# A change to a kernel

A Trainium2 kernel in raw Bass. Each change is traced through the code before it is run; then its result is given, and at the end why.

## The reference

~~~python
import numpy as np
import jax
import jax.numpy as jnp
def _softmax(x, axis=-1):
    return jax.nn.softmax(x, axis=axis)
def _gelu(x):
    return jax.nn.gelu(x, approximate=True)
def _silu(x):
    return jax.nn.silu(x)
def _sigmoid(x):
    return jax.nn.sigmoid(x)
def _layernorm(x, axis=-1, eps=1e-05):
    m = jnp.mean(x, axis=axis, keepdims=True)
    v = jnp.var(x, axis=axis, keepdims=True)
    return (x - m) / jnp.sqrt(v + eps)
def _scatter_add(tgt, idx, src, axis=0):
    return tgt.at[idx].add(src)
def _segment_sum(src, seg, n):
    return jax.ops.segment_sum(src, seg, n)
kernel_name = 'mk_gnn_resnorm_d1_gnn_r8_930787'
def setup_inputs(seed: int=0):
    np.random.seed(seed)
    _w = jnp.asarray
    def _rec_inputs():
        import jax
        import jax.numpy as jnp
        _gk = jax.random.key(seed)
        x = -0.0003713 + 1 * jax.random.normal(jax.random.fold_in(_gk, 1), (6250, 128), jnp.float32)
        _s = jax.random.randint(jax.random.fold_in(_gk, 2), (100000,), 0, 6250, jnp.int32)
        _d = jax.random.randint(jax.random.fold_in(_gk, 3), (100000,), 0, 6250, jnp.int32)
        _loop = jnp.arange(6250, dtype=jnp.int32)
        src = jnp.concatenate([_s, _d, _loop])
        dst = jnp.concatenate([_d, _s, _loop])
        _o = jnp.argsort(dst, stable=True)
        src = src[_o]
        dst = dst[_o]
        edge_attr_128 = 0.000189758 + 1.00013 * jax.random.normal(jax.random.fold_in(_gk, 11), (206250, 128), jnp.float32)
        return (x, src, dst, edge_attr_128)
    x, src, dst, edge_attr_128 = _rec_inputs()
    def _L0_gnn_setup():
        import jax, jax.numpy as jnp
        import numpy as np
        EPS = 1e-05
        key = jax.random.key(seed)
        ks = jax.random.split(key, 10)
        N, E, D = (12500, 50000, 128)
        H = 2 * D
        x = jax.random.normal(ks[0], (N, D), dtype=jnp.float32)
        edge_index = jax.random.randint(ks[1], (2, E), 0, N, dtype=jnp.int64)
        edge_attr = jax.random.normal(ks[2], (E, D), dtype=jnp.float32)
        s = 1.0 / np.sqrt(D)
        W1 = jax.random.uniform(ks[3], (D, H), jnp.float32, -s, s)
        b1 = jnp.zeros((H,), jnp.float32)
        W2 = jax.random.uniform(ks[4], (H, D), jnp.float32, -1.0 / np.sqrt(H), 1.0 / np.sqrt(H))
        b2 = jnp.zeros((D,), jnp.float32)
        ln_w = jnp.ones((D,), jnp.float32)
        ln_b = jnp.zeros((D,), jnp.float32)
        gn_w = jnp.ones((D,), jnp.float32)
        gn_b = jnp.zeros((D,), jnp.float32)
        gn_ms = jnp.ones((D,), jnp.float32)
        return {'x': x, 'edge_index': edge_index, 'edge_attr': edge_attr, 'W1': W1, 'b1': b1, 'W2': W2, 'b2': b2, 'ln_w': ln_w, 'ln_b': ln_b, 'gn_w': gn_w, 'gn_b': gn_b, 'gn_ms': gn_ms}
    _L0_gnn_all = _L0_gnn_setup()
    _L0_gnn_in = {k: v for k, v in _L0_gnn_all.items() if k in ('W1', 'b1', 'W2', 'b2', 'ln_w', 'ln_b', 'gn_w', 'gn_b', 'gn_ms')}
    del _L0_gnn_all
    return {'x': x, 'src': src, 'dst': dst, 'edge_attr_128': edge_attr_128, 'L0_gnn_W1': _L0_gnn_in['W1'], 'L0_gnn_b1': _L0_gnn_in['b1'], 'L0_gnn_W2': _L0_gnn_in['W2'], 'L0_gnn_b2': _L0_gnn_in['b2'], 'L0_gnn_ln_w': _L0_gnn_in['ln_w'], 'L0_gnn_ln_b': _L0_gnn_in['ln_b'], 'L0_gnn_gn_w': _L0_gnn_in['gn_w'], 'L0_gnn_gn_b': _L0_gnn_in['gn_b'], 'L0_gnn_gn_ms': _L0_gnn_in['gn_ms']}
def reference(x, src, dst, edge_attr_128, L0_gnn_W1, L0_gnn_b1, L0_gnn_W2, L0_gnn_b2, L0_gnn_ln_w, L0_gnn_ln_b, L0_gnn_gn_w, L0_gnn_gn_b, L0_gnn_gn_ms):
    import jax
    import jax.numpy as jnp
    def _L0_gnn_ref(x, edge_index, edge_attr, W1, b1, W2, b2, ln_w, ln_b, gn_w, gn_b, gn_ms):
        import jax, jax.numpy as jnp
        import numpy as np
        EPS = 1e-05
        N = x.shape[0]
        src, dst = (edge_index[0], edge_index[1])
        msg = x[src] + edge_attr
        agg = jax.ops.segment_sum(msg, dst, num_segments=N)
        h = jax.nn.relu(agg @ W1 + b1) @ W2 + b2
        mu = jnp.mean(h)
        var = jnp.mean((h - mu) ** 2)
        h = (h - mu) * jax.lax.rsqrt(var + EPS) * ln_w + ln_b
        mean = jnp.mean(h, axis=0)
        sub = h - gn_ms * mean
        gvar = jnp.mean(sub ** 2, axis=0)
        h = sub * jax.lax.rsqrt(gvar + EPS) * gn_w + gn_b
        h = jax.nn.gelu(h)
        return h + x
    edge_index = jnp.stack([src, dst])
    x = _layernorm(x + _L0_gnn_ref(x, edge_index, edge_attr_128, L0_gnn_W1, L0_gnn_b1, L0_gnn_W2, L0_gnn_b2, L0_gnn_ln_w, L0_gnn_ln_b, L0_gnn_gn_w, L0_gnn_gn_b, L0_gnn_gn_ms), axis=-1)
    return x
_drawn_inputs = setup_inputs
def setup_inputs(seed=0):
    import zlib
    import numpy as np
    out = dict(_drawn_inputs(seed))
    spreads = {'L0_gnn_b1': (0.0, 0.8),
     'L0_gnn_b2': (0.0, 0.8),
     'L0_gnn_ln_w': (1.0, 0.6),
     'L0_gnn_ln_b': (0.0, 0.8),
     'L0_gnn_gn_w': (1.0, 0.2),
     'L0_gnn_gn_b': (0.0, 0.1),
     'L0_gnn_gn_ms': (1.0, 0.2)}
    factors = {}
    for name, (base, spread) in spreads.items():
        noise = np.random.default_rng([zlib.crc32(name.encode()), seed]).standard_normal(out[name].shape)
        drawn = base * np.exp(spread * noise) if base else spread * noise
        out[name] = jnp.asarray(drawn.astype(out[name].dtype))
    for name, factor in factors.items():
        out[name] = (out[name] * factor).astype(out[name].dtype)
    return out
~~~

## The kernel

This version passes the check below. Parts that the changes do not touch are left out, as marked.

~~~python
from contextlib import ExitStack
import concourse.bass as bass
from concourse import mybir
ALU = mybir.AluOpType
ACT = mybir.ActivationFunctionType
F32 = mybir.dt.float32
F32R = mybir.dt.float32r
BF16 = mybir.dt.bfloat16
I32 = mybir.dt.int32
I16 = mybir.dt.int16
AX_X = mybir.AxisListType.X
P = 128
EPS = 1e-5
SUBS = 4
PER = 6
SUB = P * PER
GROUP = SUBS * SUB
WINDOW = P // SUBS
SPREAD = P
HALF = SUBS * PER // 2
HALVES = 4
# ... lines 22 to 27 left out
G_WINDOW = 72
G_HALF = G_TILES // 2
PAIR = 2
STRIDE = 16
CHUNK = 250
PAIRS = CHUNK // PAIR
# ... lines 34 to 39 left out
MARKED = 3
# ... lines 41 to 44 left out
RING = 4
# ... lines 46 to 48 left out
LEAD = 4
PER_PAIR = 5
# ... lines 51 to 60 left out
TURNS_AT = ({16: 0, 24: 1}, {12: 2, 20: 3})
KEYS_COPY_AT = 20
COVER_AT = 4
LAST_TURN_Q = 10
PIECES = ((0, 4), (4, 14), (14, 25))
SEARCH = 11
# ... lines 67 to 75 stand in the diff
    H = W1.shape[1]
    HC = H // P
# ... lines 78 to 83 stand in the diff
    G_GROUPS = G_FULL + 1
    CHUNKS = N // CHUNK
    PAIRED = CHUNKS // 2
    EVEN = GROUPS // 32 * 32
    assert D == P and 0 < REST < SUB and REST_P * PER == REST and GROUPS <= 96 and FULL == LEAD + PAIRED * PER_PAIR + GPC + 1
    assert G_REST_E > G_HALF and EVEN < FULL
    assert CHUNKS * CHUNK == N and len(EDGES_OF) == BATCHES + 1 and CHUNKS % 2 == 1 and LEAD == HPC and PIECES[-1][1] == CHUNKS
    PASSES = -(-N // G_WINDOW)
    NT = -(-N // P)
    LAST = N - (NT - 1) * P
    BLOCKS = (NT - 1) // BLOCK
    assert NT % PIECE == 0
    assert BLOCKS * BLOCK == NT - 1 and BLOCKS % 2 == 0
    KEYS = PAIR * NT
# ... lines 98 to 103 left out
    NPAIR = N // PAIR
    ROWS = E // STRIDE + 1
    LISTED = (ROWS - 1) * STRIDE + P
    assert N <= 1 << DST_SHIFT and 0 < LISTED - E <= P and LISTED % STRIDE == 0 and (ET * SPAN + P) // STRIDE < ROWS and STRIDE == 1 << 4
    listed = nc.dram_tensor("listed", (LISTED,), I32, kind="Internal").ap()
    listed_rows = bass.AP(listed.tensor, 0, [[STRIDE, LISTED // STRIDE], [1, STRIDE]])
    with ExitStack() as ctx:
        def sb(name, shape, dt=F32):
            return ctx.enter_context(nc.sbuf_tensor(name, shape, dt))
        def psum(name, shape, dt=F32):
            return ctx.enter_context(nc.psum_tensor(name, shape, dt))
        def sem(name):
            return ctx.enter_context(nc.semaphore(name))
        edges = sb("edges", [P, HALVES, HALF * D])
        onehot = sb("onehot", [P, PLACES, HALF * WINDOW])
        counts_at = -(-nc.sbuf_base // 32) * 32
        counts = sb("counts", [P, NT, CHUNK + AHEAD_N], F32R)
# ... lines 121 to 123 left out
        x_hi = sb("x_hi", [P, NT, D], F32R)
        x_lo = sb("x_lo", [P, NT, D], F32R)
        LW = P * BP
        KW = KEYS * BP
        pool_m = sb("pool_m", [P, max(2 * NT * D, MARKED * (LW + KW))], BF16)
# ... lines 129 to 132 left out
        x_raw = pool_m[:, 0:2 * NT * D].bitcast(F32)
        xs = x_raw.rearrange("p (t d) -> p t d", d=D)
        behind = pool_m[:, 2 * NT * D:MARKED * (LW + KW)]
        first_below = behind[:, 0:SETS * PIECES[0][1] * PAIRS].rearrange("p (s v) -> p s v", s=SETS)
        behind_f = behind.bitcast(F32)
        lnstats = behind_f[:, 0:6 * NT].rearrange("p (t s) -> p t s", s=6)
# ... lines 139 to 144 stand in the diff
        agg = sb("agg", [P, N + SPREAD])
        h = agg[:, 0:N]
        rows_i = agg[:, 0:GROUP].bitcast(I32)
        rows_f = agg[:, 0:GROUP]
        src_rows = agg[:, GROUP:2 * GROUP].bitcast(I32)
        dst_cols = sb("dst_cols", [P, GROUPS, SUBS * PER], BF16)
# ... lines 151 to 156 left out
        g_edges = edges[:, :, :].rearrange("p s e -> p (s e)")[:, 0:4 * G_HALF * D].rearrange("p (s e) -> p s e", s=4)
        g_onehot = onehot[:, :, :].rearrange("p s e -> p (s e)")[:, 0:2 * G_HALF * G_WINDOW].rearrange(
            "p (s e) -> p s e", s=2)
        hidden = onehot[:, :, :].rearrange("p s e -> p (s e)")[:, 0:2 * HC * CHUNK].rearrange(
            "p (u k n) -> p u k n", u=2, k=HC)
        gelu = behind_f[:, 10 * NT + 6 * CHUNKS:10 * NT + 6 * CHUNKS + 2 * BLOCK * P].rearrange("p (u n) -> p u n", u=2)
        after_gelu = 10 * NT + 6 * CHUNKS + 2 * BLOCK * P
        w1 = behind_f[:, after_gelu:after_gelu + H]
        w2 = behind_f[:, after_gelu + H:after_gelu + H + HC * D].rearrange("p (k d) -> p k d", k=HC)
        b1c = sb("b1c", [P, HC])
        par = sb("par", [P, 6])
        B2, LNW, LNB, GNW, GNB, GNM = range(6)
# ... lines 169 to 197 left out
        ident = sb("ident", [P, P])
# ... lines 199 to 206 left out
        mv = sb("mv", [P, 2])
        st = sb("st", [P, 24])
# ... lines 209 to 217 left out
        hps = [banks[2], banks[3]]
        ys = [banks[i] for i in (4, 5, 7, 0, 1, 2, 3)]
        twice = counts[:, 0, 0:P]
# ... lines 221 to 243 left out
        tail_loaded = sem("tail_loaded")
# ... lines 245 to 291 left out
        h_summed = sem("h_summed")
        h_ready = sem("h_ready")
        h_stats = sem("h_stats")
        norm = sem("norm")
        mean_in = sem("mean_in")
        mean_summed = sem("mean_summed")
        affine_ready = sem("affine_ready")
        act_ready = sem("act_ready")
        out_turned = sem("out_turned")
# ... lines 301 to 306 stand in the diff
        scales_ready = sem("scales_ready")
        out_ready = sem("out_ready")
        act_out_ready = sem("act_out_ready")
        out_stored = sem("out_stored")
        HP = PER // 2 * D
        edge_full = edge_attr[0:FULL * GROUP, :].rearrange("(g s p e) d -> g p s (e d)", s=SUBS, p=P, e=PER)
        edge_rest = edge_attr[FULL * GROUP:E, :].rearrange("(p e) d -> p (e d)", e=PER)
        dst_full = dst[0:FULL * GROUP].rearrange("(g e) -> g e", e=GROUP)
        dst_rest = dst[FULL * GROUP:E].rearrange("(a e) -> a e", a=1)
        src_full = src[0:FULL * GROUP].rearrange("(g e) -> g e", e=GROUP)
        src_rest = src[FULL * GROUP:E].rearrange("(a e) -> a e", a=1)
        G_HD = G_HALF * D
# ... lines 319 to 325 left out
        def load_g_rest(eng, loaded):
            for k in range(2):
                more = min(G_HALF, G_REST_E - k * G_HALF) * D
# ... lines 329 to 333 left out
        def _(sp):
            sp.dma_start(rows_i[0:EVEN, :], dst_full[0:EVEN, :]).then_inc(dst_loaded, 16)
            sp.wait_ge(rows_padded, 2)
            sp.dma_start(rows_i[EVEN:FULL, :], dst_full[EVEN:FULL, :]).then_inc(dst_loaded, 16)
            sp.dma_start(rows_i[FULL:GROUPS, 0:REST], dst_rest).then_inc(dst_loaded, 16)
            sp.wait_ge(src_loaded, 48)
            sp.wait_ge(rows_padded, 3)
            sp.dma_start(x_raw[:, 0:(NT - 1) * D].rearrange("p (t d) -> p t d", d=D),
                         x[0:(NT - 1) * P, :].rearrange("(t p) d -> p t d", p=P)).then_inc(x_loaded, 16)
            sp.dma_start(x_raw[0:LAST, (NT - 1) * D:NT * D], x[(NT - 1) * P:N, :]).then_inc(x_loaded, 16)
            def load(g, k, u, free):
                sp.wait_ge(halves_free, free)
                sp.dma_start(edges[:, u, :].rearrange("p (s e) -> p s e", s=SUBS), edge_full[g, :, :, k * HP:(k + 1) * HP]
# ... lines 347 to 352 left out
                load(i // 2, i % 2, i % HALVES, i + 1)
            with sp.Fori(0, PAIRED) as p:
                load_pair(p, 2 * PER_PAIR)
            load_pair(PAIRED, HPC)
            for k in range(2):
# ... lines 358 to 364 stand in the diff
            sp.dma_start(w1[:, :], W1).then_inc(weights_loaded, 16)
            sp.dma_start(w2[:, :, :], W2.rearrange("(c p) d -> p c d", p=P)).then_inc(weights_loaded, 16)
            for c in range(HC):
                sp.dma_start(b1c[:, c:c + 1], column(b1[c * P:(c + 1) * P])).then_inc(weights_loaded, 16)
            def general(n):
                sp.wait_ge(slots_clear, n + 1)
                sp.sem_inc(passes_begun, 1)
            def load_group(g, n):
                general(n)
                for k in range(2):
                    sp.dma_start(g_edges[:, k, :], g_full[g, :, k * G_HD:(k + 1) * G_HD]).then_inc(group_loaded, 16)
                for to, a in ((edge_dst, dst), (edge_src, src)):
                    v = a[0:G_FULL * G_GROUP].rearrange("(g p j) -> g p j", p=P, j=G_TILES)
                    sp.dma_start(to[:, :], v[g, :, :]).then_inc(group_loaded, 16)
                for _ in range(4):
                    sp.sem_inc(group_loaded, 16)
            sp.wait_ge(mode_ready, 1)
            with sp.If(sp.value_load(flag_i[0:1, 0:1], min_val=0, max_val=1) > 0):
                with sp.Fori(0, PASSES) as w:
                    with sp.Fori(0, G_FULL) as g:
                        load_group(g, w * G_GROUPS + g)
                    general(w * G_GROUPS + G_FULL)
                    load_g_rest(sp, group_loaded)
                    for to, a in ((edge_dst, dst), (edge_src, src)):
                        whole = a[g_rest0:g_rest0 + G_REST_P * G_TILES].rearrange("(p j) -> p j", j=G_TILES)
# ... lines 390 to 403 stand in the diff
                      allow_small_or_imprecise_dtypes=True)
            pool.iota(prow_i[:, :], [[0, 1]], base=0, channel_multiplier=1)
            pool.iota(pair_i[:, :], [[PAIR * PAIRS, CHUNKS + 3]], base=0, channel_multiplier=PAIR)
            pool.memset(ones_b[:, :], 1.0).then_inc(consts_ready, 1)
            for a, b in PIECES:
                at, to = a * PAIRS, b * PAIRS if b < CHUNKS else NPAIR + 7
                pool.iota(pair_row[:, at:to], [[1, to - at]], base=at, channel_multiplier=0,
# ... lines 411 to 432 left out
            with pool.Fori(1, CHUNKS + 2) as c:
                gather_begins(c)
                gather_near(c)
            gather_begins(CHUNKS + 2)
            pool.wait_ge(begins_loaded, (CHUNKS + 3) * 16)
            pool.memset(ones, 1.0).then_inc(ones_ready, 1)
            pool.wait_ge(mode_ready, 1)
            with pool.If(pool.value_load(flag_i[0:1, 0:1], min_val=0, max_val=1) > 0):
                with pool.Fori(0, PASSES * G_GROUPS) as n:
                    pool.wait_ge(group_loaded, (n + 1) * 128)
                    pool.sem_inc(gathers_begun, 1)
                    for j in range(G_TILES):
                        pool.indirect_dma_start(g_edges[:, 2 + j // G_HALF, (j % G_HALF) * D:(j % G_HALF + 1) * D], None, x,
# ... lines 446 to 456 stand in the diff
            act.dma_start(src_rows[EVEN:FULL, :], src_full[EVEN:FULL, :]).then_inc(src_loaded, 16)
            act.dma_start(src_rows[FULL:GROUPS, 0:REST], src_rest).then_inc(src_loaded, 16)
            act.wait_ge(rows_padded, 1)
            whole = (SETS - 1) * P
            with nc.allow_non_contiguous_dma("a word of each tile"):
# ... lines 462 to 476 left out
            listed_full = listed[0:FULL * GROUP].rearrange("(g e) -> g e", e=GROUP)
            act.dma_start(listed_full[0:EVEN, :], src_rows[0:EVEN, :]).then_inc(listed_stored, 16)
            act.dma_start(listed_full[EVEN:FULL, :], src_rows[EVEN:FULL, :]).then_inc(listed_stored, 16)
            act.dma_start(listed[FULL * GROUP:E].rearrange("(a e) -> a e", a=1), src_rows[FULL:GROUPS, 0:REST]
# ... lines 481 to 492 left out
            def copy_keys(c):
                act.wait_ge(marks_ready, c * BATCHES)
                act.wait_ge(keys_turned, c + 1)
                for at, to in ((LO0, turned_lo), (KEY0, turned_key)):
                    nc.scalar.copy(to[:, 0:PAIRS], turn_ps[:, at:at + PAIRS]).then_inc(keys_ready, 1)
# ... lines 498 to 546 left out
            copy_sums(FULL, 1)
# ... lines 548 to 553 left out
            def relu(u, count):
                act.wait_ge(z_ready, count)
                for c in range(HC):
                    nc.scalar.activation(hidden[:, u, c, :], zps[u][:, c, 0:CHUNK], ACT.Relu,
                                         bias=b1c[:, c:c + 1]).then_inc(hidden_ready, 1)
            with act.Fori(0, CHUNKS // 2) as it:
                for u in range(2):
                    relu(u, it * 2 + (u + 1))
            relu(0, CHUNKS)
            act.wait_ge(affine_ready, 1)
            def scale_block(k):
                act.wait_ge(scales_ready, 1 + max(i for i, (a, b) in enumerate(PARTS) if a <= k))
                for t in range(BLOCK):
                    at = k * BLOCK + t
                    nc.scalar.activation(xs[:, at, :], ys[k % RINGED][:, t * P:(t + 1) * P], ACT.Identity,
                                         scale=rstd[:, at:at + 1], bias=lnshift[:, at:at + 1]).then_inc(act_out_ready, 1)
            for k in range(BLOCKS + 1):
                width = BLOCK * P if k < BLOCKS else LAST
                if k >= 2:
# ... lines 573 to 582 stand in the diff
                a, b = PIECES[piece]
                for i in range(SETS):
                    n = piece * SETS + i
                    if piece == 0:
                        pe.wait_ge(below_ready, i + 1)
                    else:
                        pe.wait_ge(signs_ready, n + 1 - SETS)
                    for c in range(a, b):
                        of = first_below[:, i] if piece == 0 else below[:, n - SETS]
                        last = nc.tensor.matmul(tile_ps[0:PAIRS, c:c + 1], of[:, (c - a) * PAIRS:(c - a + 1) * PAIRS],
                                                ones_b[:, :], start=(n == 0 and c == 0), stop=(i == SETS - 1),
                                                skip_group_check=True)
                    last.then_inc(below_used, 1)
# ... lines 596 to 600 left out
            nc.tensor.matmul(sps[:, 0:GROUPS], first_wide[0:GROUPS, :, :].rearrange("g s w -> g (s w)"),
                             ident[0:GROUPS, 0:GROUPS], start=True, stop=True, skip_group_check=True)
            nc.tensor.matmul(sps[0:1, P:P + GROUPS], first_of[0:GROUPS, 0:1], ident[0:GROUPS, 0:GROUPS],
                             start=False, stop=True, skip_group_check=True).then_inc(base_summed, 1)
            rows = rows_f.rearrange("g (s p e) -> g s p e", s=SUBS, e=PER)
            for t in range(SUBS * PER):
                k, s, j = t // HALF, t % HALF // (PER // 2), t % (PER // 2)
                last = nc.tensor.transpose(banks[t // PER][:, t % PER * GROUPS:(t % PER + 1) * GROUPS],
                                           rows[0:GROUPS, s, :, k * (PER // 2) + j], ident[0:GROUPS, 0:GROUPS])
                if t % PER == PER - 1:
                    last.then_inc(turned, 1)
            def sum_half(u, s, k, subs=SUBS):
                oh = onehot[:, u % PLACES, :].rearrange("p (j w) -> p j w", w=WINDOW)
                for j in range(PER // 2):
                    for b in range(subs):
                        t = b * (PER // 2) + j
                        last = nc.tensor.matmul(eps[s][b * WINDOW:(b + 1) * WINDOW, :], oh[:, t, :],
                                                edges[:, u, t * D:(t + 1) * D], start=(k == 0 and j == 0),
                                                stop=(k == 1 and j == PER // 2 - 1), skip_group_check=True)
                last.then_inc(halves_free, 1)
            def begin_half(g, k, loaded, count, after=False):
                pe.wait_ge(onehot_ready, g * 2 + (k + 1))
                if k == 0:
                    pe.wait_ge(edges_added, g + (2 if after else 1))
                pe.wait_ge(loaded, count)
# ... lines 626 to 638 left out
            def turn_keys(c):
                pe.wait_ge(keys_made, c + 1)
                for at, rows in ((LO0, lo_f), (KEY0, node_f)):
                    last = nc.tensor.transpose(turn_ps[:, at:at + PAIRS], rows[0:PAIRS, :], ident[0:PAIRS, 0:PAIRS])
                last.then_inc(keys_turned, 1)
# ... lines 644 to 648 left out
            def count_bank(c, k):
# ... lines 650 to 652 left out
                if k >= RING:
                    if k - RING in KEPT:
                        pe.wait_ge(banks_kept, c * len(KEPT) + (KEPT.index(k - RING) + 1))
                    else:
                        pe.wait_ge(banks_free, c * (BANKS - len(KEPT)) + (k + 1 - RING - sum(j < k - RING for j in KEPT)))
                for i in range(BANK):
# ... lines 659 to 661 left out
                    last = nc.tensor.matmul(cps[k % RING][:, i * KEYS:(i + 1) * KEYS],
# ... lines 663 to 665 left out
                                            skip_group_check=True)
                last.then_inc(banks_done, 1)
            def finish_edges(q):
                if q in (4, 8):
                    k = (4, 8).index(q)
                    begin_half(FULL - 1, k, edge_loaded[k], 16 * (GPC + USES[k] * PAIRED + 2))
# ... lines 672 to 682 stand in the diff
                    pe.wait_ge(cover_in, 1)
                    pe.wait_ge(keys_ready, 2 * CHUNKS)
                    nc.tensor.matmul(turn_ps[:, 0:TURNS + 2], ones, st[:, COVER:COVER + TURNS + 2], start=True, stop=True
                                     ).then_inc(cover_summed, 1)
            def count_chunk(c, p, odd, halves, more=True):
                first = p * PER_PAIR + LEAD
                for k in range(COUNTED, BANKS):
                    count_bank(c, k)
                    if k in HALVES_AT[:halves]:
                        i = HALVES_AT.index(k) + odd * PER_PAIR
                        j, u = i // 2, SLOT[i]
                        begin_half(first + j, i % 2, edge_loaded[u],
                                   p * (16 * USES[u]) + 16 * (GPC + i // HALVES + 1), after=(j == 0))
                        sum_half(u, j % GPC, i % 2)
                    if k in TURNS_AT[odd]:
                        j = TURNS_AT[odd][k]
                        turn_sums(first + j, j % GPC)
# ... lines 700 to 705 left out
                for q in range(NT):
                    if odd and q == LAST_TURN_Q:
                        turn_sums(first + (PER_PAIR - 1), 0)
# ... lines 709 to 713 left out
                    for part in (x_hi, x_lo):
                        last = nc.tensor.matmul(sps[:, 0:CHUNK], part[:, q, :], counts[:, q, at:at + CHUNK],
                                                start=(q == 0 and part is x_hi), stop=(q == NT - 1 and part is x_lo))
                last.then_inc(chunk_summed, 1)
            pe.wait_ge(x_split, NT // PIECE)
# ... lines 719 to 725 left out
            with pe.If(pe.value_load(flag_i[0:1, 0:1], min_val=0, max_val=1) > 0):
                with pe.Fori(0, PASSES * G_GROUPS) as n:
                    pe.wait_ge(group_marked, n + 1)
                    pe.wait_ge(group_gathered, (n + 1) * (16 * G_TILES))
                    for i in range(4):
                        oh = g_onehot[:, i % 2, :].rearrange("p (j w) -> p j w", w=G_WINDOW)
                        for j in range(G_HALF):
                            last = nc.tensor.matmul(eps[0][0:G_WINDOW, :], oh[:, j, :], g_edges[:, i, j * D:(j + 1) * D],
                                                    start=(i == 0 and j == 0), stop=(i == 3 and j == G_HALF - 1))
                    last.then_inc(group_summed, 1)
# ... lines 736 to 740 left out
            def up(c, u, free):
                if free is not None:
                    pe.wait_ge(hidden_ready, free)
                for k in range(HC):
                    last = nc.tensor.matmul(zps[u][:, k, 0:CHUNK], w1[:, k * P:(k + 1) * P],
                                            agg[:, bass.ds(c * CHUNK, CHUNK)], start=True, stop=True,
                                            skip_group_check=True)
                last.then_inc(z_ready, 1)
            def down(u, count, free):
                pe.wait_ge(hidden_ready, count)
                if free is not None:
                    pe.wait_ge(h_ready, free)
                for k in range(HC):
                    last = nc.tensor.matmul(hps[u][:, 0:CHUNK], w2[:, k, :], hidden[:, u, k, :],
                                            start=(k == 0), stop=(k == HC - 1))
                last.then_inc(h_summed, 1)
            up(0, 0, None)
            up(1, 1, None)
            down(0, HC, None)
            up(2, 0, HC)
            down(1, 2 * HC, None)
            with pe.Fori(0, (CHUNKS - 3) // 2) as it:
                for u in range(2):
# ... lines 764 to 785 stand in the diff
            for k in range(2):
                pe.wait_ge(mean_in, k + 1)
                nc.tensor.matmul(turn_ps[:, k:k + 1], ones, st[:, k:k + 1],
                                 start=True, stop=True, skip_group_check=True).then_inc(mean_summed, 1)
            pe.wait_ge(hidden_ready, CHUNKS * HC)
# ... lines 791 to 799 stand in the diff
            steps = [0]
            def link(ins, chain, count):
                count[0] += 1
                ins.then_inc(chain, 1)
                dve.wait_ge(chain, count[0])
            link(dve.memset(tile_end_i[:, :], 2 * N), setup, steps)
            dve.engine_nop().then_inc(rows_padded, 1)
            link(dve.memset(rows_i[EVEN:96, REST:GROUP], PAD), setup, steps)
            dve.engine_nop().then_inc(rows_padded, 1)
            dve.memset(no_edges[:, :], NO_EDGE)
            link(dve.memset(x_raw[96:P, (NT - 1) * D:NT * D], 0.0), setup, steps)
            dve.engine_nop().then_inc(rows_padded, 1)
            dve.wait_ge(consts_ready, 1)
            dve.tensor_scalar(pair_key[:, :], pair_i[:, :], -float(NT), None, ALU.mult)
            for i, value in enumerate((-(KEYS - 1) / 2, KEYS / 2)):
# ... lines 815 to 818 left out
            link(dve.tensor_scalar(pair_w[:, :], pair_i[:, :], float(1 << DST_SHIFT), None, ALU.mult), setup, steps)
            dve.tensor_scalar(ident[:, :], iota_f, prow_f[:, 0:1], None, ALU.is_equal
# ... lines 821 to 846 left out
            dve.engine_nop().then_inc(listed_ready, 1)
# ... lines 848 to 850 left out
            dve.engine_nop().then_inc(ends_ready, 1)
# ... lines 852 to 854 left out
            dve.engine_nop().then_inc(tiles_read, 1)
# ... lines 856 to 861 left out
            for s in range(SUBS):
                part = rows_f[0:GROUPS, s * SUB:(s + 1) * SUB]
                dve.tensor_scalar(part, part, first_of[0:GROUPS, s:s + 1], None, ALU.subtract).then_inc(setup, 1)
# ... lines 865 to 867 left out
            dve.engine_nop().then_inc(rows_ready, 1)
# ... lines 869 to 910 left out
            dve.engine_nop().then_inc(pads_ready, 1)
# ... lines 912 to 934 left out
            def widen_words(c):
                dve.wait_ge(words_split, c * 3 + 3)
                dve.tensor_copy(lo_f[0:PAIRS, :], lo_i[0:PAIRS, :]).then_inc(words_wide, 1)
                dve.tensor_scalar(node_f[0:PAIRS, :], node_i[0:PAIRS, :], float(NT), pair_key[0:PAIRS, c:c + 1],
                                  ALU.mult, ALU.add).then_inc(words_wide, 1)
# ... lines 940 to 944 left out
            def mark_batch(c, b):
# ... lines 946 to 951 left out
                for rows, to, n in ((turned_lo, mark_lo, P), (turned_key, mark_key, KEYS)):
                    of = rows[:, EDGES_OF[b]:EDGES_OF[b + 1]].rearrange("p (b a r) -> p b a r", a=1, r=INTER)
                    wide = [P, (EDGES_OF[b + 1] - EDGES_OF[b]) // INTER, n, INTER]
                    last = dve.tensor_tensor(to[b % MARKED][:, 0:wide[1]], values[:, :, 0:n, :].to_broadcast(wide),
                                             of.to_broadcast(wide), ALU.is_equal)
                last.then_inc(marks_ready, 1)
# ... lines 958 to 963 left out
            def add_chunk(c, groups, odd):
                dve.wait_ge(chunk_summed, c + 2)
                dve.wait_ge(edges_added, groups + 2)
                if odd:
# ... lines 968 to 970 left out
                    dve.tensor_tensor(at, at, sps[:, 0:CHUNK - AHEAD_N], ALU.add).then_inc(chunk_added, 1)
                else:
                    at = agg[:, bass.ds(c * CHUNK, CHUNK)]
                    dve.tensor_tensor(at, at, sps[:, 0:CHUNK], ALU.add).then_inc(chunk_added, 1)
# ... lines 975 to 994 left out
            dve.wait_ge(x_split, NT // PIECE)
# ... lines 996 to 1013 left out
            def even(c, p, last=False):
                first = p * PER_PAIR + LEAD
# ... lines 1016 to 1039 left out
            def odd(c, p):
                first = p * PER_PAIR + LEAD
# ... lines 1042 to 1068 left out
            def step(ins):
                link(ins, norm, steps)
# ... lines 1071 to 1077 left out
            dve.wait_ge(cover_counted, CHUNKS + 1)
# ... lines 1079 to 1088 left out
            dve.wait_ge(banks_done, (CHUNKS - 1) * BANKS + (LAST_BANK[MARKED - 1] + CREDIT))
# ... lines 1090 to 1093 left out
            dve.engine_nop().then_inc(cover_in, 1)
# ... lines 1095 to 1106 left out
            dve.engine_nop().then_inc(mode_ready, 1)
            flag = dve.value_load(flag_i[0:1, 0:1], min_val=0, max_val=1)
            add_chunk(CHUNKS - 1, GROUPS, 0)
            dve.wait_ge(chunk_added, CHUNKS + 1)
            with dve.If(flag > 0):
                dve.memset(agg[:, :], 0.0).then_inc(agg_clear, 1)
                dve.memset(pass_base[:, :], -float(G_WINDOW)).then_inc(agg_clear, 1)
                dve.wait_ge(agg_clear, 2)
                with dve.Fori(0, PASSES) as w:
                    dve.tensor_scalar(pass_base[:, :], pass_base[:, :], float(G_WINDOW), None, ALU.add
# ... lines 1117 to 1119 left out
                    with dve.Fori(0, G_GROUPS) as g:
# ... lines 1121 to 1124 left out
                        dve.tensor_scalar(edge_dst_f[:, :], edge_dst[:, :], pass_base[:, 0:1], None, ALU.subtract
                                          ).then_inc(gchain, 1)
                        dve.wait_ge(gchain, n + 1)
                        for k in range(2):
                            oh = g_onehot[:, k, :].rearrange("p (j w) -> p j w", w=G_WINDOW)
                            near_k = edge_dst_f[:, k * G_HALF:(k + 1) * G_HALF].rearrange("p (j a) -> p j a", a=1)
                            last = dve.tensor_tensor(oh, g_window, near_k.to_broadcast([P, G_HALF, G_WINDOW]), ALU.is_equal)
                        last.then_inc(group_marked, 1)
                        dve.wait_ge(group_turned, n + 1)
                        at = agg[:, bass.ds(w * G_WINDOW, G_WINDOW)]
                        dve.tensor_tensor(at, at, turned_sum[0][:, 0:G_WINDOW], ALU.add).then_inc(group_added, 1)
                        dve.wait_ge(group_added, n + 1)
            dve.engine_nop().then_inc(agg_ready, 1)
# ... lines 1138 to 1143 stand in the diff
            step(dve.tensor_tensor(c(15), c(14), par[:, LNB:LNB + 1], ALU.mult))
            def keep(c, u, count):
                hc = h[:, bass.ds(c * CHUNK, CHUNK)]
                dve.wait_ge(h_summed, count)
                dve.tensor_scalar(hc, hps[u][:, 0:CHUNK], par[:, B2:B2 + 1], None, ALU.add).then_inc(h_ready, 1)
                dve.wait_ge(h_ready, count)
                dve.bn_stats(stats[:, bass.ds(c, 1), :].rearrange("p a s -> p (a s)"), hc).then_inc(h_stats, 1)
# ... lines 1151 to 1164 stand in the diff
            dve.tensor_scalar(c(1), c(3), 1.0 / D, None, ALU.mult).then_inc(mean_in, 1)
            step(dve.tensor_tensor(c(6), c(2), c(14), ALU.mult))
            step(dve.tensor_tensor(c(8), c(6), m, ALU.subtract))
            dve.wait_ge(mean_summed, 2)
            dve.tensor_scalar(c(3), turn_ps[:, 1:2], EPS, None, ALU.add).then_inc(roots_in, 1)
            dve.wait_ge(roots_out, 1)
            step(dve.tensor_tensor(c(5), c(4), par[:, LNW:LNW + 1], ALU.mult))
            go(dve.tensor_scalar(c(7), c(6), c(5), c(15), ALU.mult, ALU.add))
            go(dve.tensor_scalar(c(11), c(8), c(5), c(15), ALU.mult, ALU.add))
            step(dve.tensor_tensor(c(9), c(5), c(5), ALU.mult))
            step(dve.tensor_tensor(c(7), c(7), c(7), ALU.mult))
            step(dve.scalar_tensor_tensor(c(9), v, c(9), c(7), ALU.mult, ALU.add))
            dve.tensor_scalar(c(9), c(9), EPS, None, ALU.add).then_inc(roots_in, 1)
            dve.wait_ge(roots_out, 2)
# ... lines 1179 to 1184 stand in the diff
            steps = [1]
            def lnstep(ins):
                link(ins, ln, steps)
            def measure(k):
                dve.wait_ge(out_turned, k + 1)
                tiles, rows = (BLOCK, P) if k < BLOCKS else (1, LAST)
                for t in range(tiles):
                    dve.bn_stats(lnstats[0:rows, k * BLOCK + t, :], ys[k % RINGED][0:rows, t * P:(t + 1) * P]
                                 ).then_inc(ln_stats, 1)
# ... lines 1194 to 1213 stand in the diff
                                      rstd[0:rows, at:at + 1], lnshift[0:rows, at:at + 1], ALU.mult, ALU.add
                                      ).then_inc(out_ready, 1)
            ends = [b - 1 for a, b in PARTS]
            tiles = [(a * BLOCK, min(b * BLOCK, NT)) for a, b in PARTS]
            for k in range(BLOCKS + 1):
# ... lines 1219 to 1230 stand in the diff
_OUTS = [((6250, 128), 'float32')]
def kernel(**inputs):
    import numpy as _np
    import concourse.bacc as _bacc
    from concourse import mybir as _mybir
    from concourse.bass_utils import run_bass_kernel_spmd as _run
    nc = _bacc.Bacc("TRN2", target_bir_lowering=False, num_devices=1)
    arrays, args = {}, []
    for name in _INS:
        a = _np.ascontiguousarray(inputs[name])
        arrays[f"in_{name}_dram"] = a
        args.append(nc.dram_tensor(f"in_{name}_dram", a.shape, _mybir.dt.from_np(a.dtype), kind="ExternalInput").ap())
    for i, (shape, dtype) in enumerate(_OUTS):
        dt = _mybir.dt.from_np(_np.dtype(dtype))
        args.append(nc.dram_tensor(f"out_{i}_dram", shape, dt, kind="ExternalOutput").ap())
# ... lines 1246 to 1249 left out
~~~

## The check

Each version is built for the chip and then run in the instruction-level simulator with its race detector on. The run must end, and the outputs must be finite and agree with the reference within bounds. A version can fail by a data race, a semaphore race, a deadlock, NaN or inf, wrong values, a read of memory that it has not written, or a refusal by the build. The simulator fills memory that was never written with NaN and refuses most reads of bytes that still belong to an earlier tile.

## Change 1, to the kernel above

~~~diff
--- before.py
+++ after.py
@@ -67,9 +67,13 @@
 PIECE = 7
 BLOCK = 4
 RINGED = 7
-LAG = 5
-PARTS = ((0, 4), (4, 8), (8, 11), (11, 13))
-STORES = ((0, 2), (2, 4), (4, 6), (6, 8), (8, 10), (10, 11), (11, 12))
+ACT_SCALES = {7: (0,), 8: (2,), 9: (4,), 11: (5,), 12: (6, 7, 9, 11)}
+DVE_SCALES = {6: (1,), 7: (3,)}
+DVE_LAST = (8, 10)
+BY_ACT = sum(ACT_SCALES.values(), ())
+BY_DVE = sum(DVE_SCALES.values(), ()) + DVE_LAST
+PARTS = ((0, 3), (3, 6), (6, 9), (9, 11), (11, 13))
+EVEN_LAST = 96
 def gnn_kernel(nc, x, src, dst, edge_attr, W1, b1, W2, b2, ln_w, ln_b, gn_w, gn_b, gn_ms, out):
     N, D = x.shape
     E = src.shape[0]
@@ -78,6 +82,7 @@
     FULL = E // GROUP
     REST = E - FULL * GROUP
     REST_P = REST // PER
+    REST_EVEN = REST_P // 16 * 16
     GROUPS = FULL + 1
     G_FULL = E // G_GROUP
     G_REST_P, G_REST_E = (E - G_FULL * G_GROUP) // G_TILES, (E - G_FULL * G_GROUP) % G_TILES
@@ -139,6 +144,7 @@
         lnsum, lngap, rstd = [behind_f[:, k * NT:(k + 1) * NT] for k in (6, 7, 8)]
         half_power = counts[:, 0, P:P + 20].bitcast(F32)
         lnshift = behind_f[:, 9 * NT:10 * NT]
+        joined = behind_f[:, 10 * NT + 6 * CHUNKS:10 * NT + 6 * CHUNKS + 9]
         stats = behind_f[:, 10 * NT:10 * NT + 6 * CHUNKS].rearrange("p (c s) -> p c s", s=6)
         value_row = sb("value_row", [P, P * INTER], BF16)
         values = value_row[:, :].rearrange("p (a v r) -> p a v r", a=1, r=INTER)
@@ -301,6 +307,7 @@
         twice_ready = sem("twice_ready")
         power_ready = sem("power_ready")
         roots_in = sem("roots_in")
+        sums_made = sem("sums_made")
         roots_out = sem("roots_out")
         ln_stats = sem("ln_stats")
         ln = sem("ln")
@@ -358,7 +365,8 @@
                 load(FULL - 1, k, k, 2 * (FULL - 1) + k + 1)
             sp.wait_ge(halves_free, 2 * FULL + 2)
             for k in range(2):
-                sp.dma_start(edges[0:REST_P, 2 + k, 0:HP], edge_rest[:, k * HP:(k + 1) * HP]).then_inc(tail_loaded, 16)
+                for a, b in ((0, REST_EVEN), (REST_EVEN, REST_P)):
+                    sp.dma_start(edges[a:b, 2 + k, 0:HP], edge_rest[a:b, k * HP:(k + 1) * HP]).then_inc(tail_loaded, 16)
             for k, a in enumerate((b2, ln_w, ln_b, gn_w, gn_b, gn_ms)):
                 sp.dma_start(par[:, k:k + 1], column(a)).then_inc(params_loaded, 16)
             sp.wait_ge(banks_done, (CHUNKS - 1) * BANKS + (LAST_BANK[MARKED - 1] + CREDIT))
@@ -390,14 +398,19 @@
                         more = a[g_rest0 + G_REST_P * G_TILES:E].rearrange("(a j) -> a j", a=1)
                         sp.dma_start(to[0:G_REST_P, :], whole).then_inc(group_loaded, 16)
                         sp.dma_start(to[G_REST_P:G_REST_P + 1, 0:G_REST_E], more).then_inc(group_loaded, 16)
-            for a, b in STORES:
-                sp.wait_ge(out_ready, BLOCK * (b // 2))
-                sp.wait_ge(act_out_ready, BLOCK * ((b + 1) // 2))
-                sp.dma_start(out[a * BLOCK * P:b * BLOCK * P, :].rearrange("(t p) d -> p t d", p=P),
-                             xs[:, a * BLOCK:b * BLOCK, :]).then_inc(out_stored, 16)
-            sp.wait_ge(out_ready, BLOCK * BLOCKS // 2 + 1)
-            sp.dma_start(out[(NT - 1) * P:N, :], xs[0:LAST, NT - 1, :]).then_inc(out_stored, 16)
-            sp.wait_ge(out_stored, 16 * (len(STORES) + 1))
+            def wait_scaled(k):
+                if k in BY_ACT:
+                    sp.wait_ge(act_out_ready, BLOCK * (BY_ACT.index(k) + 1))
+                else:
+                    sp.wait_ge(out_ready, BLOCK * (BY_DVE.index(k) + 1))
+            for k in range(BLOCKS):
+                wait_scaled(k)
+                sp.dma_start(out[k * BLOCK * P:(k + 1) * BLOCK * P, :].rearrange("(t p) d -> p t d", p=P),
+                             xs[:, k * BLOCK:(k + 1) * BLOCK, :]).then_inc(out_stored, 16)
+            sp.wait_ge(out_ready, BLOCK * len(BY_DVE) + 1)
+            for a, b in ((0, EVEN_LAST), (EVEN_LAST, LAST)):
+                sp.dma_start(out[(NT - 1) * P + a:(NT - 1) * P + b, :], xs[a:b, NT - 1, :]).then_inc(out_stored, 16)
+            sp.wait_ge(out_stored, 16 * (BLOCKS + 2))
         @block.gpsimd
         def _(pool):
             pool.iota(value_row[:, :], [[1, P], [0, INTER]], base=0, channel_multiplier=0,
@@ -446,11 +459,20 @@
                                                 bass.IndirectOffsetOnAxis(edge_src[:, j:j + 1], 0)
                                                 ).then_inc(group_gathered, 16)
             pool.wait_ge(power_ready, 1)
-            powers = [(c3, c3p) for c3, c3p in ((st[:, 3:4], st[:, 4:5]), (st[:, 9:10], st[:, 9:10]))]
-            powers += [(rstd[:, a * BLOCK:min(b * BLOCK, NT)],) * 2 for a, b in PARTS]
-            for n, (base, to) in enumerate(powers):
+            for n, (base, to) in enumerate(((st[:, 3:4], st[:, 4:5]), (st[:, 9:10], st[:, 9:10]))):
                 pool.wait_ge(roots_in, n + 1)
-                pool.tensor_tensor(to, base, half_power[:, 0:base.shape[1]], ALU.pow).then_inc(roots_out, 1)
+                pool.tensor_tensor(to, base, half_power[:, 0:1], ALU.pow).then_inc(roots_out, 1)
+            for n, (a, b) in enumerate((a * BLOCK, min(b * BLOCK, NT)) for a, b in PARTS):
+                total, scale, half = lnsum[:, a:b], rstd[:, a:b], half_power[:, 0:b - a]
+                pool.wait_ge(ln_stats, b)
+                pool.tensor_tensor(total, lnstats[:, a:b, 1], lnstats[:, a:b, 4], ALU.add).then_inc(sums_made, 1)
+                pool.wait_ge(sums_made, 2 * n + 1)
+                pool.tensor_tensor(total, total, half, ALU.mult).then_inc(sums_made, 1)
+                pool.wait_ge(sums_made, 2 * n + 2)
+                pool.wait_ge(roots_in, n + 3)
+                pool.tensor_tensor(scale, scale, half, ALU.pow).then_inc(roots_out, 1)
+                pool.wait_ge(roots_out, n + 3)
+                pool.tensor_tensor(lnshift[:, a:b], total, scale, ALU.mult).then_inc(scales_ready, 1)
         @block.scalar
         def _(act):
             act.dma_start(src_rows[0:EVEN, :], src_full[0:EVEN, :]).then_inc(src_loaded, 16)
@@ -573,10 +595,8 @@
                     act.wait_ge(out_turned, k - 1)
                 nc.scalar.activation(gelu[:, k % 2, 0:width], h[:, k * BLOCK * P:k * BLOCK * P + width],
                                      ACT.Gelu_apprx_tanh, scale=st[:, 10:11], bias=st[:, 12:13]).then_inc(act_ready, 1)
-                if k >= LAG and (k - LAG) % 2 == 0:
-                    scale_block(k - LAG)
-            for k in range(BLOCKS - LAG + 1, BLOCKS, 2):
-                scale_block(k)
+                for done in ACT_SCALES.get(k, ()):
+                    scale_block(done)
         @block.tensor
         def _(pe):
             def search(piece):
@@ -672,11 +692,11 @@
                     sum_half(k, 0, k)
                 if q == 16:
                     turn_sums(FULL - 1, 0)
-                if q in (20, 24):
-                    k = (20, 24).index(q)
-                    begin_half(FULL, k, tail_loaded, 32)
+                if q in (24, 28):
+                    k = (24, 28).index(q)
+                    begin_half(FULL, k, tail_loaded, 64)
                     sum_half(2 + k, 1, k, subs=1)
-                if q == 32:
+                if q == 34:
                     turn_sums(FULL, 1)
                 if q == 38:
                     pe.wait_ge(ones_ready, 1)
@@ -764,22 +784,32 @@
                     up(it * 2 + (u + 3), 1 - u, it * (2 * HC) + (u + 2) * HC)
                     down(u, it * (2 * HC) + (u + 3) * HC, it * 2 + (u + 1))
             down(0, CHUNKS * HC, CHUNKS - 2)
-            def double(k):
-                if k >= RINGED:
-                    pe.wait_ge((act_out_ready, out_ready)[(k - RINGED) % 2], BLOCK * ((k - RINGED) // 2 + 1))
+            def double(k, first=True):
                 width = BLOCK if k < BLOCKS else 1
                 for part in (x_hi, x_lo):
-                    nc.tensor.matmul(ys[k % RINGED][:, 0:width * P], twice,
-                                     part[:, k * BLOCK:k * BLOCK + width, :].rearrange("p t d -> p (t d)"),
-                                     start=(part is x_hi), stop=False, skip_group_check=True)
+                    last = nc.tensor.matmul(ys[k % RINGED][:, 0:width * P], twice,
+                                            part[:, k * BLOCK:k * BLOCK + width, :].rearrange("p t d -> p (t d)"),
+                                            start=first and part is x_hi, stop=not first and part is x_lo,
+                                            skip_group_check=True)
+                return last
+            def turn_onto(k):
+                pe.wait_ge(act_ready, k + 1)
+                for t in range(0, BLOCK * P, P):
+                    last = nc.tensor.matmul(ys[k][:, t:t + P], gelu[:, k % 2, t:t + P], ident[:, :],
+                                            start=False, stop=True, skip_group_check=True)
+                last.then_inc(out_turned, 1)
             def turn(k):
+                done = k - RINGED
+                if done in BY_ACT:
+                    pe.wait_ge(act_out_ready, BLOCK * (BY_ACT.index(done) + 1))
+                elif done in BY_DVE:
+                    pe.wait_ge(out_ready, BLOCK * (BY_DVE.index(done) + 1))
                 pe.wait_ge(act_ready, k + 1)
                 width = BLOCK * P if k < BLOCKS else LAST
                 for t in range(0, width, P):
                     rows = min(P, width - t)
-                    last = nc.tensor.matmul(ys[k % RINGED][0:rows, t:t + P], gelu[:, k % 2, t:t + rows], ident[:, :],
-                                            start=False, stop=True, skip_group_check=True)
-                last.then_inc(out_turned, 1)
+                    nc.tensor.transpose(ys[k % RINGED][0:rows, t:t + P], gelu[:, k % 2, t:t + rows], ident[:, :])
+                double(k, first=False).then_inc(out_turned, 1)
             pe.wait_ge(twice_ready, 1)
             for k in range(3):
                 double(k)
@@ -791,9 +821,9 @@
             pe.wait_ge(h_ready, CHUNKS)
             for k in range(3, RINGED):
                 double(k)
-            for k in range(BLOCKS + 1):
-                if k >= RINGED:
-                    double(k)
+            for k in range(RINGED):
+                turn_onto(k)
+            for k in range(RINGED, BLOCKS + 1):
                 turn(k)
         @block.vector
         def _(dve):
@@ -1138,6 +1168,7 @@
             def c(k):
                 return st[:, k:k + 1]
             dve.tensor_scalar(twice, ident[:, :], 2.0, None, ALU.mult).then_inc(twice_ready, 1)
+            step(dve.memset(joined[:, 0:1], float((CHUNKS - 1) * CHUNK)))
             dve.memset(half_power, -0.5).then_inc(power_ready, 1)
             dve.wait_ge(params_loaded, 16 * 6)
             step(dve.tensor_scalar(c(14), par[:, GNM:GNM + 1], -1.0, 1.0, ALU.mult, ALU.add))
@@ -1151,14 +1182,21 @@
             with dve.Fori(0, CHUNKS // 2) as it:
                 for u in range(2):
                     keep(it * 2 + u, u, it * 2 + (u + 1))
-            keep(CHUNKS - 1, 0, CHUNKS)
-            dve.wait_ge(h_stats, CHUNKS)
+            dve.wait_ge(h_stats, CHUNKS - 1)
+            step(dve.bn_aggr(mv[:, :], stats[:, 0:CHUNKS - 1, :].rearrange("p c s -> p (c s)")))
+            step(dve.tensor_scalar(joined[:, 1:2], mv[:, 0:1], par[:, B2:B2 + 1], None, ALU.subtract))
+            step(dve.tensor_scalar(joined[:, 2:3], mv[:, 1:2], float((CHUNKS - 1) * CHUNK), None, ALU.mult))
+            dve.wait_ge(h_summed, CHUNKS)
+            step(dve.bn_stats(joined[:, 3:9], hps[0][:, 0:CHUNK]))
             def go(ins):
                 steps[0] += 1
                 ins.then_inc(norm, 1)
             m, v = mv[:, 0:1], mv[:, 1:2]
-            step(dve.bn_aggr(mv[:, :], stats[:, :, :].rearrange("p c s -> p (c s)")))
+            step(dve.bn_aggr(mv[:, :], joined[:, 0:9]))
+            step(dve.tensor_scalar(m, m, par[:, B2:B2 + 1], None, ALU.add))
             dve.tensor_scalar(c(0), m, 1.0 / D, None, ALU.mult).then_inc(mean_in, 1)
+            dve.tensor_scalar(h[:, (CHUNKS - 1) * CHUNK:CHUNKS * CHUNK], hps[0][:, 0:CHUNK], par[:, B2:B2 + 1], None, ALU.add
+                              ).then_inc(h_ready, 1)
             dve.wait_ge(mean_summed, 1)
             step(dve.tensor_tensor(c(2), m, turn_ps[:, 0:1], ALU.subtract))
             step(dve.scalar_tensor_tensor(c(3), c(2), c(2), v, ALU.mult, ALU.add))
@@ -1179,6 +1217,7 @@
             step(dve.tensor_tensor(c(13), c(9), par[:, GNW:GNW + 1], ALU.mult))
             go(dve.tensor_tensor(c(10), c(13), c(5), ALU.mult))
             step(dve.tensor_scalar(c(12), c(11), c(13), par[:, GNB:GNB + 1], ALU.mult, ALU.add))
+            dve.wait_ge(h_ready, CHUNKS)
             dve.engine_nop().then_inc(affine_ready, 1)
             dve.memset(lnstats[:, NT - 1, :], 1.0).then_inc(ln, 1)
             dve.wait_ge(ln, 1)
@@ -1194,20 +1233,14 @@
             def scales(a, b):
                 dve.wait_ge(ln_stats, b)
                 even, odd = lnstats[:, a:b, 1], lnstats[:, a:b, 4]
-                total, gap, scale = lnsum[:, a:b], lngap[:, a:b], rstd[:, a:b]
+                gap, scale = lngap[:, a:b], rstd[:, a:b]
+                dve.scalar_tensor_tensor(scale, lnstats[:, a:b, 2], EPS * D, lnstats[:, a:b, 5], ALU.add, ALU.add)
                 lnstep(dve.tensor_tensor(gap, even, odd, ALU.subtract))
-                dve.tensor_tensor(total, even, odd, ALU.add)
-                dve.tensor_tensor(scale, lnstats[:, a:b, 2], lnstats[:, a:b, 5], ALU.add)
                 lnstep(dve.scalar_tensor_tensor(gap, gap, 0.25, gap, ALU.mult, ALU.mult))
-                lnstep(dve.scalar_tensor_tensor(scale, scale, 1.0 / D, gap, ALU.mult, ALU.add))
-                dve.tensor_scalar(scale, scale, EPS, None, ALU.add).then_inc(roots_in, 1)
-            def shifts(part, a, b):
-                total, scale = lnsum[:, a:b], rstd[:, a:b]
-                dve.wait_ge(roots_out, 3 + part)
-                lnstep(dve.scalar_tensor_tensor(lnshift[:, a:b], total, -0.5, scale, ALU.mult, ALU.mult))
-                dve.engine_nop().then_inc(scales_ready, 1)
+                dve.scalar_tensor_tensor(scale, scale, 1.0 / D, gap, ALU.mult, ALU.add).then_inc(roots_in, 1)
             def scale_block(k):
                 tiles, rows = (BLOCK, P) if k < BLOCKS else (1, LAST)
+                dve.wait_ge(scales_ready, 1 + max(i for i, (a, b) in enumerate(PARTS) if a <= k))
                 for t in range(tiles):
                     at = k * BLOCK + t
                     dve.tensor_scalar(xs[0:rows, at, :], ys[k % RINGED][0:rows, t * P:(t + 1) * P],
@@ -1219,12 +1252,9 @@
                 measure(k)
                 if k in ends:
                     scales(*tiles[ends.index(k)])
-                if k - 1 in ends:
-                    shifts(ends.index(k - 1), *tiles[ends.index(k - 1)])
-                if k >= PARTS[0][1] and k % 2 == 0:
-                    scale_block(k - 3)
-            shifts(len(PARTS) - 1, *tiles[-1])
-            for k in (BLOCKS - 1, BLOCKS):
+                for done in DVE_SCALES.get(k, ()):
+                    scale_block(done)
+            for k in DVE_LAST + (BLOCKS,):
                 scale_block(k)
 _INS = ['x', 'src', 'dst', 'edge_attr_128', 'L0_gnn_W1', 'L0_gnn_b1', 'L0_gnn_W2', 'L0_gnn_b2', 'L0_gnn_ln_w',
         'L0_gnn_ln_b', 'L0_gnn_gn_w', 'L0_gnn_gn_b', 'L0_gnn_gn_ms']
~~~

### Trace

1. The hunks, in order.
- Constants: `LAG` and `STORES` go. `ACT_SCALES`, `DVE_SCALES`, `DVE_LAST`, five `PARTS` and `EVEN_LAST` come.
- `REST_EVEN`: 71 // 16 * 16 = 64.
- `joined`: nine fp32 columns behind `stats`. `sums_made`: a new semaphore.
- SP: tail load as four DMAs; stores per block, the last one split at 96.
- Pool: it now computes the LayerNorm sums, powers and shifts.
- ACT: scaling follows `ACT_SCALES`.
- PE: tail halves at q 24/28, turn at 34; `double` gains `first`; `turn_onto` for blocks 0..6; `turn` now transposes, then doubles.
- DVE: the last chunk is joined from PSUM, its `h` written later; `scales` shortened, `shifts` removed, scaling by table.

2. Sizes. N = 6250, NT = 49, LAST = 106, BLOCKS = 12, CHUNKS = 25. E = 206250, FULL = 67, REST = 426, REST_P = 71. `BY_ACT` = (0,2,4,5,6,7,9,11) and `BY_DVE` = (1,3,8,10), so every block 0..11 appears once. PARTS in tiles: (0,12), (12,24), (24,36), (36,44), (44,49). `ends` = 2, 5, 8, 10, 12.

3. Tail load. Do rows or counts go missing? Ranges 0:64 and 64:71 for two halves make four DMAs, 64 in total. `begin_half(FULL, k, tail_loaded, 64)` waits for all of them, so no partial sum of two DMAs can satisfy it early. The turn at q = 34 follows the second half at q = 28. Closed for the printed lines.

4. `joined`. Does it collide with `gelu`, which starts at the same column? ACT writes `gelu` only after `affine_ready`, which DVE raises after both aggregates have completed through `step`. Does the early memset hit marks still being read by PE? `add_chunk(CHUNKS - 1, ...)` has already waited for the last `chunk_summed`, behind all counting matmuls. Closed.

5. Statistics. `joined[0]` = 6000, `[1]` = mean − B2, `[2]` = var·6000, then the two triples from `bn_stats` on raw PSUM. That is the count, mean, count·variance layout that `lnstats` columns 1, 2, 4, 5 also imply. B2 is added back to the mean; variance is unaffected. Each `step` waits on `norm`. Whether `bn_aggr` accepts three triples rests on the builder; nothing printed refuses it.

6. The last `h` chunk. It is written with `h_ready`, after `h_summed` 25. PE waits `h_ready` 25 before `double(3)` and later reuse banks 0..3. DVE waits `h_ready` 25 before `affine_ready`, so ACT's reads are ordered. Does PE deadlock? It waits `mean_in` 1 and 2, neither of which depends on those later doubles. Closed.

7. Pool LayerNorm. `half_power` has 10 fp32 columns if its 20 columns were 2-byte, but `counts` is F32R, so there are 20; the widest part needs 12. Part 0 waits `ln_stats` 12, `sums_made` 1 and 2, `roots_in` 3, then `roots_out` 3; the last waits `ln_stats` 49, `roots_in` 7, `roots_out` 7. DVE raises `roots_in` twice, then once a part. All operands are SBUF, as Pool needs. Value: sum·(−0.5)·rstd = −mean·rstd. DVE gives (M2e + EPS·D + M2o)/D + gap²/4, which is var + EPS. The first write of `scale` has two waited instructions behind it before it is read. Both scalers wait for `scales_ready`. Correct.

8. Ring order and deadlock. `turn(7)` needs block 0, which ACT scales after gelu 7; gelu 7 needs `out_turned` 6, and part 0 needs only block 2 measured. `turn(8)` needs block 1, scaled by DVE at k = 6. `turn(9)` needs block 2 (ACT, k = 8). `turn(10)` needs block 3 (DVE, k = 7, after `turn(7)`). `turn(11)` needs block 4 (ACT, k = 9, needing `out_turned` 8). `turn(12)` needs block 5 (ACT, k = 11, needing `out_turned` 10). At k = 12 ACT waits `out_turned` 11, then scales 6, 7, 9 and 11; the last needs part 4, hence `turn(12)`, which needs only block 5. There is no cycle. Measurement precedes scaling through `scales_ready`, so a reused bank is free on both readers.

9. Stores. SP waits on the index in the owner's order: block 8 at `out_ready` 12, block 11 at `act_out_ready` 32, the last tile at `out_ready` 17. Rows 0:96 and 96:106 cover LAST. 14 stores give 16·14. Closed.

10. PSUM accumulation, blocks 0..6. `double(k)` has `start=first and part is x_hi` true for x_hi over the whole bank, x_lo adds, and `turn_onto` adds `gelu` with `start=False` at each t. Bits are set for all 512 columns. Correct.

11. Blocks 7..12. In `turn(7)`, bank `ys[0]`, the first writes are
`nc.tensor.transpose(ys[k % RINGED][0:rows, t:t + P], gelu[:, k % 2, t:t + rows], ident[:, :])`
for t = 0, 128, 256, 384, followed by `double(k, first=False)`, whose two matmuls have `start=False`. Do the doubles add to all four transposes? The call passes no start flag, and a stand-alone transpose is its own group, opening with `first_mm`. The Trainium skill's PSUM page states that `first_mm` clears the written-bits of the whole 2 KiB bank over the quadrants written, not only the output columns, and that packing four such transposes in one bank is fine only because nothing accumulates.

12. By hand for k = 7: t = 0 clears the bank's bits and sets columns 0..127. t = 128 clears them again and sets 128..255. t = 256 does the same for 256..383. After t = 384 only columns 384..511 have bits set, while the data of all four remain. The x_hi double over 0..511 then overwrites columns 0..383 and adds on 384..511; x_lo adds everywhere. Tiles 0..2 of the block hold 2x alone, without gelu; tile 3 is right.

13. Could the bits survive another way? If transposes carried no start, old bits from block 0 are set and a transpose would either add onto block 0's stale values or overwrite; the first is also wrong. Only a transpose that overwrites without clearing the neighbours' bits would rescue the sum, and the PSUM page gives no such case for fp32.

14. Middle and last trips. Blocks 8..11 repeat step 12. Block 12 has one transpose and a 128-column double, so its 106 rows come out right; rows 106..127 are not read. Affected tiles: 5 blocks × 3 = 15 of 49, or 1920 rows. Values stay finite, since 2x is normalised by its own statistics.

15. Weighing. Waits, ring order, Pool arithmetic and stores close. The certain fault on every schedule is the lost gelu term in tiles 0..2 of blocks 7..11. A doubt remains only on the unseen default flag of `transpose` and on `bn_aggr` with nine columns. The forecast is finite wrong values.

Verdict before the run: it gives wrong values (chance of passing: 10 in 100).

### Result

The version gave wrong values.

~~~text
output 0 (6250, 128): relative error 1.668e-01 (under 2e-2 is asked for); farthest at (4471, 120): -0.888306736946106 for 1.8622673749923706
~~~

## Trying a fix

Steps 11 to 14 found this: row 4471 lies in tile 34, tile 2 of block 8, among the tiles said to lose gelu. The repair tried here clears the bank's bits once, at `t == 0`; matmuls against `ident`, as in `turn_onto`, keep the transpose-first order.

~~~diff
--- before.py
+++ after.py
@@ -809,5 +809,6 @@
                 for t in range(0, width, P):
                     rows = min(P, width - t)
-                    nc.tensor.transpose(ys[k % RINGED][0:rows, t:t + P], gelu[:, k % 2, t:t + rows], ident[:, :])
+                    nc.tensor.matmul(ys[k % RINGED][0:rows, t:t + P], gelu[:, k % 2, t:t + rows], ident[:, :],
+                                     start=(t == 0), stop=False, skip_group_check=True)
                 double(k, first=False).then_inc(out_turned, 1)
             pe.wait_ge(twice_ready, 1)
~~~

The first matmul clears the bank's bits; the next three find theirs clear, overwrite and set them, so both doubles add on all 512 columns. Block 12 still has one opening matmul, and its unread rows 106 to 127 stay unread. Operands match `turn_onto`, and no wait or count changes. What remains is a value fault elsewhere that the lost gelu hid, such as `bn_aggr` over `joined`; this is unlikely. Chance of passing: 91 in 100.

The patched version passed the check.

The run bears out the bank-clear cause in the simulator, though the patch changes the kind of call and its start flag together; the patched version was not run on a chip. The patch cures the fault: it opens the bank once and leaves order, waits and counts alone. It gives up only the `nc.tensor.transpose` call of these blocks, and identity matmuls do the same turning. Another place to mend is the order: `double(k)` first, as blocks 0 to 6 do, but still behind the wait for the block that held the bank, then the turned gelu by a matmul with `start=False`.

## Why change 1 failed

The rule that decides the case is from the Trainium skill's PSUM page: a matmul without `first_mm` adds where the written-bit is set and overwrites where it is clear. That the transpose call sets `first_mm` is not printed; the result fits it.

Before the change, `double(k)` opened the whole bank with `start=(part is x_hi)`, and the turned gelu was added with `start=False`. By the measured bit rule a chip would also lose the term if the transpose call sets `first_mm`; not run.

The trace in hindsight. The forecast was right, and steps 11 and 12 decided it. Recounted, step 14 holds: 5 blocks × 3 tiles = 15 of 49, or 1920 rows. Step 11 assumed the transpose's start flag, which is not printed; the location of the error and the pass after that one call was replaced support it. Step 5 left open whether `bn_aggr` takes nine columns. The patched version keeps that call and passes, which settles it for the simulator. No second fault showed.

To carry over. When writes that accumulate in a shared PSUM bank change their order or their start flags, replay the written-bits write by write. Several starting fp32 writes to different columns of one bank, in the same 32-partition quadrants, leave only the last part's bits set, so a later whole-bank matmul without a start overwrites the others.
